# A change to a kernel

A Trainium2 kernel in raw Bass. Each change is traced through the code before it is run; then its result is given, and at the end why.

## The kernel

This version passes the check below. Parts that the changes do not touch are left out, as marked.

~~~python
from contextlib import ExitStack
import concourse.bass as bass
from concourse import mybir
F32 = mybir.dt.float32
I32 = mybir.dt.int32
BF16 = mybir.dt.bfloat16
ALU = mybir.AluOpType
ACT = mybir.ActivationFunctionType
AX = mybir.AxisListType
P = 128
NEG = -9.0e15
# ... lines 12 to 18 stand in the diff
def scope(nc, ctx):
    def sb(name, shape, dt=F32):
        return ctx.enter_context(nc.sbuf_tensor(name, shape, dt))
    def ps(name, shape, dt=F32):
        return ctx.enter_context(nc.psum_tensor(name, shape, dt))
    def sem(name):
        return ctx.enter_context(nc.semaphore(name))
    return sb, ps, sem
def any_row_flag(eng, w, flag, regs):
# ... lines 28 to 36 left out
    eng.reg_add(flag, regs[0], regs[1])
    eng.reg_add(flag, flag, regs[2])
    eng.reg_add(flag, flag, regs[3])
# ... lines 40 to 46 stand in the diff
        return w["cand_work"][:, 0:n_seg * 8]
    def each(*ops):
        for w in works:
            for op in ops:
                op(w)
        eng.drain()
    each(lambda w: eng.tensor_tensor(w["theta1"][:, :], w["theta"][:, :], w["above0"][:, :], ALU.subtract),
# ... lines 54 to 73 stand in the diff
    each(lambda w: eng.scalar_tensor_tensor(w["hit8"][:, :], w["run8"][:, :], w["theta1"][:, :],
                                            w["top8"][:, :], ALU.is_ge, ALU.mult))
    each(lambda w: eng.tensor_reduce(w["value"][:, :], w["hit8"][:, :], AX.X, ALU.max))
    each(lambda w: eng.tensor_tensor(w["value"][:, :], w["value"][:, :], w["top8"][:, 7:8], ALU.max))
# ... lines 78 to 97 left out
def next_round(eng, w, e, n_seg, seg):
    eng.scalar_tensor_tensor(w["work"][:, 0:e.shape[1]], e, w["cut"][:, :], e, ALU.is_lt, ALU.mult,
                             accum_out=w["below"][:, :])
    eng.drain()
    segment_tops(eng, w["work"], e.shape[1], w["cand"], seg)
    eng.tensor_tensor(w["above0"][:, :], w["total"][:, :], w["below"][:, :], ALU.subtract)
    eng.tensor_copy(w["was_known"][:, :], w["known"][:, :])
    eng.drain()
# ... lines 106 to 112 stand in the diff
    eng.copy_predicated(w["cut"][:, :], w["moves"][:, :].bitcast(I32), w["bound"][:, :])
    eng.copy_predicated(w["above_cut"][:, :], w["moves"][:, :].bitcast(I32), w["above"][:, :])
    eng.drain()
    set_flags(eng, [w])
def tie_round(eng, w, src):
# ... lines 118 to 121 left out
    eng.match_replace(out=w["work"][:, :], in_to_replace=w["hit8"][:, :], in_values=src, imm_value=BIG_E)
    eng.scalar_tensor_tensor(w["left"][:, :], w["cut"][:, :], -8.0, w["left"][:, :], ALU.mult, ALU.add)
# ... lines 124 to 135 stand in the diff
    eng.drain()
    set_flags(eng, works)
def while_over(eng, flag, least, times, body):
# ... lines 139 to 173 left out
def work_buffers(sb, width, seg):
    n_seg = width // seg
# ... lines 176 to 178 left out
    works = []
    for k in range(2):
        w = dict(shared)
# ... lines 182 to 188 stand in the diff
        for n in ("total", "theta", "theta1", "above0", "above", "above_cut", "bound", "value", "tau", "best",
                  "cut", "up", "many", "known", "was_known", "stays", "moves", "below", "left", "kept",
                  "mass_hi"):
# ... lines 192 to 194 left out
def layer0(nc, d, dims, H, ident):
    N, NP, T = dims
    PAIRS = T // 2
    CH = 512
    SEG = (128, 64)
    SEGS = [-(-NP // g) for g in SEG]
    NC = -(-NP // CH)
# ... lines 202 to 206 left out
    with ExitStack() as ctx:
        sb, ps, sem = scope(nc, ctx)
# ... lines 209 to 212 left out
        adj = [sb(f"adj{i}", [P, NP]) for i in range(2)]
# ... lines 214 to 216 left out
        works = work_buffers(sb, NP, 64)
# ... lines 218 to 225 left out
        gate = sb("gate", [P, 1])
        cand_raw = [sb(f"cand_raw{i}", [P, NP // 64, 8]) for i in range(2)]
        rowmax = [sb(f"rowmax{i}", [P, 1]) for i in range(2)]
        negmax = [sb(f"negmax{i}", [P, 1]) for i in range(2)]
# ... lines 230 to 238 left out
        tr = [ps(f"tr{i}", [P, CH]) for i in range(2)]
# ... lines 240 to 243 left out
        loaded = sem("l0_loaded")
        consts = sem("l0_consts")
        adj_loaded = [sem(f"l0_adj_loaded{i}") for i in range(2)]
# ... lines 247 to 261 left out
        inv_ready = sem("l0_inv_ready")
# ... lines 263 to 273 left out
        def seq(step, p, slot):
            return (p + step * PAIRS) * 2 + slot
        def chunk(step, p, slot, c):
            return step * STEP_CH + PROJ + (p * 2 + slot) * NC + c
        with nc.Block() as block:
# ... lines 279 to 338 left out
                    def pair(p, last):
                        add_self(p, 0)
                        add_self(p, 1)
                        if not last:
                            give_q(p + 1, 0)
                            give_q(p + 1, 1)
                        give_rows(p, 0)
                        give_rows(p, 1)
                        give_attended(p, 0)
                        give_attended(p, 1)
# ... lines 349 to 369 left out
                    def logits(p, k):
                        eng.wait_ge(qs_ready, seq(step, p, k) + 1)
                        for c in range(NC):
                            n = chunk(step, p, k, c)
                            b = chunk(step, 0, k, c) % 2
                            sl = cols(c, N)
                            eng.wait_ge(lg_free, n + 1)
                            eng.matmul(lg[b][:, 0:sl.stop - sl.start], qs[k][:, :], kT[:, sl],
                                       start=True, stop=True).then_inc(lg_ready, 1)
                        eng.drain()
                        eng.sem_inc(qs_free, 1)
# ... lines 381 to 432 left out
                    def pair(p, last):
                        rows(p, 0)
                        rows(p, 1)
                        if not last:
                            logits(p + 1, 0)
                            logits(p + 1, 1)
                        rows_transposed(p, 0)
                        rows_transposed(p, 1)
                        for k in range(2):
                            attend(p, k)
                            update(p, k)
# ... lines 444 to 511 left out
                    def pair(p, last):
                        exps(p, 0)
                        exps(p, 1)
                        copy_rows(p, 0)
                        copy_rows(p, 1)
                        if not last:
                            copy_logits(p + 1, 0)
                            copy_logits(p + 1, 1)
                        copy_rows_transposed(p, 0)
                        copy_rows_transposed(p, 1)
                        copy_attended(p, 0)
                        copy_attended(p, 1)
# ... lines 524 to 535 left out
            def _(eng):
# ... lines 537 to 546 left out
                for step in range(2):
                    with eng.Fori(0, PAIRS) as p:
                        for k in range(2):
# ... lines 550 to 553 left out
                            eng.tensor_reduce(rowmax[k][:, :], cand_raw[k][:, 0:SEGS[step], 0], AX.X, ALU.max)
                            eng.drain()
# ... lines 556 to 564 stand in the diff
                            if k == 0:
                                for r in range(2):
                                    eng.wait_ge(sum_ready, seq(step, p, r) + 1)
                                    eng.reciprocal(inv_sum[r][:, :], rawR[r][:, P:P + 1]).then_inc(inv_ready, 1)
def layernorm_rows(eng, x, sq, stat, rstd, std_ready, var_ready, turn, T):
# ... lines 570 to 581 left out
    eng.tensor_scalar(stat[:, :], stat[:, :], 1.0 / P, EPS, ALU.mult, ALU.add).then_inc(var_ready, 1)
# ... lines 583 to 591 left out
def normalize(nc, d, dims, H):
    N, NP, T = dims
    with ExitStack() as ctx:
        sb, ps, sem = scope(nc, ctx)
        X = sb("ln_x", [P, T, P])
# ... lines 597 to 601 left out
        loaded, var_ready, std_ready = sem("ln_loaded"), sem("ln_var_ready"), sem("ln_std_ready")
        with nc.Block() as block:
            @block.sync
            def _(eng):
                eng.dma_start(X[:, :, :], d["x_rows"]).then_inc(loaded, 16)
                eng.dma_start(g[:, :], d["ln_g"].partition_broadcast(P)).then_inc(loaded, 16)
                eng.dma_start(b[:, :], d["ln_b"].partition_broadcast(P)).then_inc(loaded, 16)
            @block.scalar
            def _(eng):
                roots(eng, stat, std_ready, var_ready, 2)
            @block.vector
            def _(eng):
                def over_tiles(v):
                    return v[:, :].unsqueeze(1).to_broadcast([P, T, P])
                layernorm_rows(eng, H, sq, stat, rstd, std_ready, var_ready, 1, T)
                eng.wait_ge(loaded, 48)
                eng.tensor_tensor(H[:, :, :], H[:, :, :], over_tiles(g), ALU.mult)
                eng.drain()
                eng.tensor_tensor(H[:, :, :], H[:, :, :], over_tiles(b), ALU.add)
                eng.drain()
# ... lines 622 to 634 stand in the diff
        dblock = [sb(f"dblock{i}", [P, P]) for i in range(2)]
        dsum = [sb(f"dsum{i}", [P, 1]) for i in range(2)]
        WT = sb("gat_WT_s", [P, HEADS, P])
        av = sb("gat_a_s", [P, HEADS, 2])
        V = sb("V", [P, 3, HEADS])
# ... lines 640 to 642 left out
        ones = sb("ones_bf", [P, 1], BF16)
        raw = sb("raw_e", [P, T, 18])
        esum = sb("esum", [P, T, 6])
        tp = [ps(f"g_tp{i}", [P, 512]) for i in range(2)]
# ... lines 647 to 651 left out
        loaded = sem("g_loaded")
        adj_loaded = [sem(f"g_adj_loaded{i}") for i in range(2)]
        adj_free = sem("g_adj_free")
        mask_free = sem("g_mask_free")
        ones_ready = sem("g_ones_ready")
        hT_turned, hT_ready = sem("g_hT_turned"), sem("g_hT_ready")
# ... lines 658 to 660 left out
        sums_ready, sums_copied = sem("g_sums_ready"), sem("g_sums_copied")
        NC = -(-T // 4)
        with nc.Block() as block:
            @block.sync
            def _(eng):
                eng.dma_start(WT[:, :, :], d["gat_WT"]).then_inc(loaded, 16)
                eng.dma_start(av[:, :, :], d["gat_a"]).then_inc(loaded, 16)
                with eng.Fori(0, PAIRS) as p:
                    for k in range(2):
# ... lines 670 to 675 stand in the diff
                eng.sem_inc(mask_free, 2)
                for c in range(NC):
                    if c >= 2:
                        eng.wait_ge(hT_ready, c - 1)
                    for j in range(4 * c, min(4 * c + 4, T)):
                        mm = eng.transpose(tp[c % 2][:, (j % 4) * P:(j % 4 + 1) * P], H[:, j, :], ident[:, :])
                    mm.then_inc(hT_turned, 1)
                eng.wait_ge(loaded, 32)
                for h in range(HEADS):
                    mm = eng.matmul(vp[:, h, :], WT[:, h, :], av[:, h, :], start=True, stop=True)
                mm.then_inc(v_summed, 1)
                eng.wait_ge(hT_ready, NC)
# ... lines 688 to 691 left out
                mm.then_inc(y_summed, 1)
                eng.wait_ge(y_ready, 1)
                eng.wait_ge(ones_ready, 1)
                def tile(p, k):
                    t = p * 2 + k
                    eng.wait_ge(mask_ready, t + 1)
                    eng.wait_ge(sums_copied, t + 1)
# ... lines 699 to 734 left out
            def _(eng):
# ... lines 736 to 739 left out
                mm.then_inc(v_ready, 1)
# ... lines 741 to 752 left out
                with eng.Fori(0, PAIRS) as p:
                    for k in range(2):
                        t = p * 2 + k
                        eng.wait_ge(adj_loaded[k], (p + 1) * 16)
# ... lines 757 to 768 left out
                eng.wait_ge(sums_copied, T + 1)
# ... lines 770 to 774 left out
def attention(nc, d, dims, H, ident, epm, negs, gsT):
    N, NP, T = dims
    HEADS = 3
    PAIRS = T // 2
    NC = -(-NP // 512)
    with ExitStack() as ctx:
        sb, ps, sem = scope(nc, ctx)
# ... lines 782 to 797 stand in the diff
             "flag_max": sb("a_flag_max", [P, 1]), "flag_int": sb("a_flag_int", [P, 1], I32)}
        tr = [ps(f"a_tr{i}", [P, 512]) for i in range(2)]
        acc = ps("a_acc", [P, P])
        rt = ps("a_rt", [P, P])
        sup = ps("a_sup", [P, P])
        loaded = sem("a_loaded")
        adj_loaded = [sem(f"a_adj_loaded{i}") for i in range(2)]
        adj_free = sem("a_adj_free")
        prob_free = sem("a_prob_free")
        eb_turned, eb_ready = sem("a_eb_turned"), sem("a_eb_ready")
        diag_out = sem("a_diag_out")
        logit_ready = sem("a_logit_ready")
        exp_ready = sem("a_exp_ready")
        inv_ready = sem("a_inv_ready")
# ... lines 812 to 814 left out
        pT_free = sem("a_pT_free")
        acc_ready = sem("a_acc_ready")
        rows_ready = sem("a_rows_ready")
        rt_ready = sem("a_rt_ready")
        rowsT_ready = sem("a_rowsT_ready")
        sup_ready = sem("a_sup_ready")
# ... lines 821 to 828 stand in the diff
                eng.dma_start(W[:, :, :], d["gat_W"]).then_inc(loaded, 16)
                with eng.Fori(0, PAIRS) as p:
                    for k in range(2):
                        eng.wait_ge(adj_free, p * 2 + k + 1)
                        eng.dma_start(adj[k][:, :], d["adj"][bass.ds((p * 2 + k) * P, P), :])\
# ... lines 834 to 840 stand in the diff
                    h, c = g // NC, g % NC
                    if g >= 2:
                        eng.wait_ge(eb_ready, g - 1)
                    for j in range(4 * c, min(4 * c + 4, T)):
                        mm = eng.transpose(tr[g % 2][:, (j % 4) * P:(j % 4 + 1) * P],
                                           epm[:, j, h:h + 1].to_broadcast([P, P]), ident[:, :])
# ... lines 847 to 891 stand in the diff
                    eng.sem_inc(copied, 1)
                for g in range(2 * HEADS * NC):
                    h, c = g // NC, g % NC
                    n = min(512, NP - c * 512)
                    eng.wait_ge(eb_turned, g + 1)
# ... lines 897 to 953 stand in the diff
            @block.vector
            def _(eng):
                flag = eng.alloc_register("negative_flag")
                regs = [eng.alloc_register(f"neg_group{q}") for q in range(4)]
                eng.memset(w["flags"][:, :], 0.0)
                eng.drain()
# ... lines 960 to 1003 stand in the diff
        bh = [sb(f"bh{g}", [1, 3 * P]) for g in range(2)]
        ones = sb("ones_row", [1, P])
        O = sb("O", [P, T, P])
# ... lines 1007 to 1029 stand in the diff
                for g, name in enumerate(("edge", "node")):
                    eng.dma_start(Wi[g][:, :], d[f"{name}_WihT"]).then_inc(loaded, 16)
# ... lines 1032 to 1037 stand in the diff
                   .then_inc(stored, 16)
                if N % P:
                    eng.dma_start(d["out"][whole * P:N, :], H[0:N % P, whole, :]).then_inc(stored, 16)
                eng.wait_ge(stored, 32 if N % P else 16)
# ... lines 1042 to 1122 stand in the diff
                eng.drain()
                layernorm_rows(eng, H, sq, stat, rstd, std_ready, var_ready, 1, T)
                eng.sem_inc(normed, 1)
def program(nc, d, dims):
    N, NP, T = dims
    with ExitStack() as ctx:
        sb, ps, sem = scope(nc, ctx)
        H = sb("H", [P, T, P])
        ident = sb("ident", [P, P])
# ... lines 1132 to 1144 stand in the diff
    import numpy as np
    import concourse.bacc as bacc
    from concourse.bass_utils import run_bass_kernel_spmd
    c = np.ascontiguousarray
    N, D = x.shape
    T = -(-N // P)
    T += T % 2
    NP = T * P
    rows = np.concatenate([x] + [x[-1:]] * (NP - N), axis=0)
# ... lines 1154 to 1169 left out
    }
    arrays = {f"in_{name}": c(a) for name, a in arrays.items()}
# ... lines 1172 to 1177 stand in the diff
    return r.results[0]["out_rows"]
~~~

## The check

Each version is built for the chip and then run in the instruction-level simulator with its race detector on. The run must end, and the outputs must be finite and agree with the reference within bounds. A version can fail by a data race, a semaphore race, a deadlock, NaN or inf, wrong values, a read of memory that it has not written, or a refusal by the build. The simulator fills memory that was never written with NaN and refuses most reads of bytes that still belong to an earlier tile.

## Change 1, to the kernel above

~~~diff
--- before.py
+++ after.py
@@ -12,7 +12,7 @@
 EPS = 1e-5
 TOP_P = 0.9
 BIG_E = 4.0
-HALVINGS = 10
+HALVINGS = (6, 8)
 LOW_BITS = 0x37C00000
 FIRST_STEP = 1 << 26
 OPEN = 16
@@ -40,7 +40,7 @@
 def segment_tops(eng, src, width, cand, seg):
     for n in range(-(-width // seg)):
         eng.max(cand[:, n, :], src[:, n * seg:min((n + 1) * seg, width)])
-def solve(eng, works, n_seg):
+def solve(eng, works, n_seg, halvings):
     def cand(w):
         return w["cand"][:, 0:n_seg, :].rearrange("p a b -> p (a b)")
     def scratch(w):
@@ -54,20 +54,20 @@
          lambda w: eng.memset(w["mid"][:, :], LOW_BITS + FIRST_STEP),
          lambda w: eng.tensor_reduce(w["tau"][:, :], w["cand"][:, 0:n_seg, 7], AX.X, ALU.max))
     step = FIRST_STEP
-    for n in range(HALVINGS):
+    for n in range(halvings):
         each(lambda w: eng.scalar_tensor_tensor(scratch(w), cand(w), w["mid"][:, :].bitcast(F32), cand(w),
                                                 ALU.is_ge, ALU.mult, accum_out=w["mass"][:, n:n + 1]))
         each(lambda w: eng.tensor_scalar(w["up"][:, :], w["mass"][:, n:n + 1], w["theta1"][:, :], float(step),
                                          ALU.is_ge, ALU.mult))
-        back = -step // 2 if n + 1 < HALVINGS else 0
+        back = -step // 2 if n + 1 < halvings else 0
         each(lambda w: eng.scalar_tensor_tensor(w["mid"][:, :], w["up"][:, :], float(back), w["mid"][:, :],
                                                 ALU.add, ALU.add))
         step //= 2
-    each(lambda w: eng.scalar_tensor_tensor(w["mass"][:, :], w["mass"][:, :], w["theta1"][:, :], w["mass"][:, :],
-                                            ALU.is_lt, ALU.mult),
+    each(lambda w: eng.scalar_tensor_tensor(w["mass"][:, 0:halvings], w["mass"][:, 0:halvings], w["theta1"][:, :],
+                                            w["mass"][:, 0:halvings], ALU.is_lt, ALU.mult),
          lambda w: eng.scalar_tensor_tensor(scratch(w), cand(w), w["mid"][:, :].bitcast(F32), cand(w),
                                             ALU.is_lt, ALU.mult))
-    each(lambda w: eng.tensor_reduce(w["mass_hi"][:, :], w["mass"][:, :], AX.X, ALU.max),
+    each(lambda w: eng.tensor_reduce(w["mass_hi"][:, :], w["mass"][:, 0:halvings], AX.X, ALU.max),
          lambda w: eng.max(w["top8"][:, :], scratch(w)))
     each(lambda w: eng.tensor_tensor_scan(w["run8"][:, :], w["top8"][:, :], w["zero8"][:, :],
                                           w["mass_hi"][:, :], ALU.add, ALU.add))
@@ -106,7 +106,7 @@
     eng.tensor_tensor(w["stays"][:, :], w["above0"][:, :], w["theta"][:, :], ALU.is_ge)
     eng.drain()
     eng.tensor_tensor(w["stays"][:, :], w["stays"][:, :], w["was_known"][:, :], ALU.max)
-    solve(eng, [w], n_seg)
+    solve(eng, [w], n_seg, max(HALVINGS))
     eng.tensor_scalar(w["moves"][:, :], w["stays"][:, :], 0.5, None, ALU.is_lt)
     eng.tensor_tensor(w["known"][:, :], w["known"][:, :], w["stays"][:, :], ALU.max)
     eng.drain()
@@ -124,12 +124,12 @@
     eng.drain()
 def more_ties(eng, w):
     eng.tensor_scalar(w["flags"][:, 0:1], w["left"][:, :], 0.0, None, ALU.is_gt)
-def start_search(eng, works):
+def start_search(eng, works, n_seg, halvings):
     for w in works:
         eng.tensor_scalar(w["theta"][:, :], w["total"][:, :], TOP_P, None, ALU.mult)
         eng.memset(w["above0"][:, :], 0.0)
     eng.drain()
-    solve(eng, works, works[0]["n_seg"])
+    solve(eng, works, n_seg, halvings)
     for w in works:
         eng.tensor_copy(w["cut"][:, :], w["bound"][:, :])
         eng.tensor_copy(w["above_cut"][:, :], w["above"][:, :])
@@ -182,7 +182,7 @@
         w["flags"] = sb(f"flags{k}", [P, 32])
         w["cand"] = sb(f"cand{k}", [P, n_seg, 8])
         w["cand_work"] = w["work"][:, k * n_seg * 8:(k + 1) * n_seg * 8]
-        w["mass"] = sb(f"mass{k}", [P, HALVINGS])
+        w["mass"] = sb(f"mass{k}", [P, max(HALVINGS)])
         w["mid"] = sb(f"mid{k}", [P, 1], I32)
         for n in ("top8", "run8", "hit8"):
             w[n] = sb(f"{n}_{k}", [P, 8])
@@ -556,9 +556,7 @@
                             eng.tensor_scalar(negmax[k][:, :], rowmax[k][:, :], -1.0, None, ALU.mult)\
                                .then_inc(negmax_ready, 1)
                         eng.wait_ge(e_ready, seq(step, p, 1) + 1)
-                        for w in works:
-                            w["n_seg"] = SEGS[step]
-                        start_search(eng, works)
+                        start_search(eng, works, SEGS[step], HALVINGS[step])
                         for k in range(2):
                             top_p_select(eng, works[k], e[k][:, :], NP, N, flag, regs)
                             eng.reciprocal(inv_kept[k][:, :], works[k]["kept"][:, :]).then_inc(w_ready, 1)
@@ -622,13 +620,15 @@
                 eng.tensor_tensor(H[:, :, :], H[:, :, :], X[:, :, :], ALU.add)
                 eng.drain()
                 layernorm_rows(eng, H, sq, stat, rstd, std_ready, var_ready, 2, T)
-def graph_sums(nc, d, dims, H, ident, diag, nsT, epm, negs):
+def graph_sums(nc, d, dims, H, ident, diag, epm, negs):
     N, NP, T = dims
     HEADS = 3
     PAIRS = T // 2
     with ExitStack() as ctx:
         sb, ps, sem = scope(nc, ctx)
         hT = sb("hT", [P, NP])
+        nsT = sb("nsT", [P, NP])
+        stored = sem("g_stored")
         adj = [sb(f"g_adj{i}", [P, NP]) for i in range(2)]
         pos = [sb(f"pos{i}", [P, NP], BF16) for i in range(2)]
         neg = [sb(f"neg{i}", [P, NP], BF16) for i in range(2)]
@@ -670,6 +670,9 @@
                         eng.wait_ge(adj_free, p * 2 + k + 1)
                         eng.dma_start(adj[k][:, :], d["adjT"][bass.ds((p * 2 + k) * P, P), :])\
                            .then_inc(adj_loaded[k], 16)
+                eng.wait_ge(sums_copied, T + 1)
+                eng.dma_start(d["nsT"], nsT[:, :]).then_inc(stored, 16)
+                eng.wait_ge(stored, 16)
             @block.tensor
             def _(eng):
                 eng.sem_inc(adj_free, 2)
@@ -782,16 +785,16 @@
         EB = sb("EB", [P, 2 * HEADS, NP])
         adj = [sb(f"a_adj{i}", [P, NP]) for i in range(2)]
         off = sb("off", [P, NP])
-        alt = sb("alt", [P, NP])
-        prob = [sb(f"prob{i}", [P, NP]) for i in range(2)]
+        negmask = sb("negmask", [P, NP], mybir.dt.uint8)
+        prob = [sb(f"prob{i}", [P, NP]) for i in range(HEADS)]
         pT = [sb(f"pT{i}", [P, 512]) for i in range(2)]
         W = sb("gat_W_s", [P, HEADS, P])
         dblock = sb("a_dblock", [P, P])
-        mx = sb("a_mx", [P, 1])
+        mx = [sb(f"a_mx{i}", [P, 1]) for i in range(HEADS)]
         gate = sb("a_gate", [P, 1])
-        negmax = [sb(f"a_negmax{i}", [P, 1]) for i in range(2)]
-        den = [sb(f"a_den{i}", [P, 1]) for i in range(2)]
-        inv = [sb(f"a_inv{i}", [P, 1]) for i in range(2)]
+        negmax = [sb(f"a_negmax{i}", [P, 1]) for i in range(HEADS)]
+        den = [sb(f"a_den{i}", [P, 1]) for i in range(HEADS)]
+        inv = [sb(f"a_inv{i}", [P, 1]) for i in range(HEADS)]
         rows = sb("a_rows", [P, P])
         rowsT = sb("a_rowsT", [P, HEADS, P])
         w = {"flags": sb("a_flags", [P, 32]), "flags_t": sb("a_flags_t", [P, 32]),
@@ -821,8 +824,8 @@
         sup_copied = sem("a_sup_copied")
         def seq(p, k, h):
             return (p * 2 + k) * HEADS + h
-        def slot(k, h):
-            return (k * HEADS + h) % 2
+        def ring(k, h, c):
+            return ((k * HEADS + h) * NC + c) % 2
         with nc.Block() as block:
             @block.sync
             def _(eng):
@@ -834,7 +837,7 @@
                            .then_inc(adj_loaded[k], 16)
             @block.tensor
             def _(eng):
-                eng.sem_inc(prob_free, 2)
+                eng.sem_inc(prob_free, 3)
                 eng.sem_inc(pT_free, 2)
                 eng.sem_inc(sup_ready, 1)
                 for g in range(2 * HEADS * NC):
@@ -847,45 +850,55 @@
                     mm.then_inc(eb_turned, 1)
                 eng.wait_ge(eb_ready, 2 * HEADS * NC)
                 eng.wait_ge(loaded, 16)
-                def head(p, k, h):
+                def finish(p, k, h):
                     q = seq(p, k, h)
-                    b = slot(k, h)
+                    eng.wait_ge(rows_ready, q + 2)
+                    eng.wait_ge(rowsT_ready, q + 1)
+                    eng.transpose(rt[:, :], rows[:, :], ident[:, :]).then_inc(rt_ready, 1)
+                    if h == HEADS - 1:
+                        eng.wait_ge(rowsT_ready, q + 2)
+                        eng.wait_ge(sup_copied, p * 2 + k + 1)
+                        for g in range(HEADS):
+                            mm = eng.matmul(sup[:, :], W[:, g, :], rowsT[:, g, :],
+                                            start=(g == 0), stop=(g == HEADS - 1))
+                        mm.then_inc(sup_ready, 1)
+                def head(p, k, h, before):
+                    q = seq(p, k, h)
                     eng.wait_ge(weight_ready, q + 1)
                     def turn(c):
                         for j in range(4 * c, min(4 * c + 4, T)):
-                            mm = eng.transpose(tr[(b * NC + c) % 2][:, (j % 4) * P:(j % 4 + 1) * P],
-                                               prob[b][:, j * P:(j + 1) * P], ident[:, :])
+                            mm = eng.transpose(tr[ring(k, h, c)][:, (j % 4) * P:(j % 4 + 1) * P],
+                                               prob[h][:, j * P:(j + 1) * P], ident[:, :])
                         mm.then_inc(tr_ready, 1)
                     turn(0)
                     for c in range(NC):
                         if c + 1 < NC:
                             turn(c + 1)
-                        if c + 2 == NC:
-                            eng.drain()
-                            eng.sem_inc(prob_free, 1)
+                        if c == 3 and before is not None:
+                            finish(*before)
                         eng.wait_ge(pT_ready, q * NC + c + 1)
                         if c == 0:
                             eng.wait_ge(rows_ready, q + 1)
                         for j in range(4 * c, min(4 * c + 4, T)):
-                            mm = eng.matmul(acc[:, :], pT[(b * NC + c) % 2][:, (j % 4) * P:(j % 4 + 1) * P],
+                            mm = eng.matmul(acc[:, :], pT[ring(k, h, c)][:, (j % 4) * P:(j % 4 + 1) * P],
                                             H[:, j, :], start=(j == 0), stop=(j == T - 1))
+                            if c + 2 == NC and j == 4 * c:
+                                mm.then_inc(prob_free, 1)
                         if c == NC - 1:
                             mm.then_inc(acc_ready, 1)
-                        eng.drain()
-                        eng.sem_inc(pT_free, 1)
-                    eng.wait_ge(rows_ready, q + 2)
-                    eng.wait_ge(rowsT_ready, q + 1)
-                    eng.transpose(rt[:, :], rows[:, :], ident[:, :]).then_inc(rt_ready, 1)
-                with eng.Fori(0, PAIRS) as p:
+                            eng.drain()
+                            eng.sem_inc(pT_free, 1)
+                        else:
+                            mm.then_inc(pT_free, 1)
+                def pair(p, before):
                     for k in range(2):
                         for h in range(HEADS):
-                            head(p, k, h)
-                        eng.wait_ge(rowsT_ready, seq(p, k, HEADS - 1) + 2)
-                        eng.wait_ge(sup_copied, p * 2 + k + 1)
-                        for h in range(HEADS):
-                            mm = eng.matmul(sup[:, :], W[:, h, :], rowsT[:, h, :],
-                                            start=(h == 0), stop=(h == HEADS - 1))
-                        mm.then_inc(sup_ready, 1)
+                            head(p, k, h, before)
+                            before = (p, k, h)
+                pair(0, None)
+                with eng.Fori(1, PAIRS) as p:
+                    pair(p, (p - 1, 1, HEADS - 1))
+                finish(PAIRS - 1, 1, HEADS - 1)
             @block.scalar
             def _(eng):
                 for copied in (rows_ready, rowsT_ready, sup_copied):
@@ -897,57 +910,61 @@
                     eng.activation(EB[:, h, c * 512:c * 512 + n], tr[g % 2][:, 0:n], ACT.Copy)\
                        .then_inc(eb_ready, 1)
                 def exp(p, k, h):
-                    b = slot(k, h)
                     eng.wait_ge(logit_ready, seq(p, k, h) + 1)
-                    eng.activation(prob[b][:, :], prob[b][:, :], ACT.Exp, bias=negmax[b][:, :],
-                                   accum_out=den[b][:, :])
+                    eng.activation(prob[h][:, :], prob[h][:, :], ACT.Exp, bias=negmax[h][:, :],
+                                   accum_out=den[h][:, :])
                     eng.drain()
                     eng.sem_inc(exp_ready, 1)
-                def copies(p, k, h):
-                    b = slot(k, h)
+                def finish(p, k, h):
+                    q = seq(p, k, h)
+                    t = p * 2 + k
+                    eng.wait_ge(rt_ready, q + 1)
+                    if h == 0:
+                        eng.wait_ge(sup_ready, t + 1)
+                    eng.activation(rowsT[:, h, :], rt[:, :], ACT.Copy).then_inc(rowsT_ready, 1)
+                    if h == HEADS - 1:
+                        eng.wait_ge(sup_ready, t + 2)
+                        eng.activation(gsT[:, bass.ds(t * P, P)], sup[:, :], ACT.Copy, scale=1.0 / HEADS)
+                        eng.drain()
+                        eng.sem_inc(sup_copied, 1)
+                def copies(p, k, h, before):
                     q = seq(p, k, h)
                     for c in range(NC):
                         n = min(512, NP - c * 512)
                         eng.wait_ge(tr_ready, q * NC + c + 1)
                         eng.wait_ge(pT_free, q * NC + c + 1)
-                        eng.activation(pT[(b * NC + c) % 2][:, 0:n], tr[(b * NC + c) % 2][:, 0:n], ACT.Copy)\
+                        eng.activation(pT[ring(k, h, c)][:, 0:n], tr[ring(k, h, c)][:, 0:n], ACT.Copy)\
                            .then_inc(pT_ready, 1)
+                        if c == 4 and before is not None:
+                            finish(*before)
                     eng.wait_ge(acc_ready, q + 1)
                     eng.wait_ge(inv_ready, q + 1)
-                    eng.activation(rows[:, :], acc[:, :], ACT.Copy, scale=inv[b][:, :]).then_inc(rows_ready, 1)
-                    eng.wait_ge(rt_ready, q + 1)
-                    if h == 0:
-                        eng.wait_ge(sup_ready, p * 2 + k + 1)
-                    eng.activation(rowsT[:, h, :], rt[:, :], ACT.Copy).then_inc(rowsT_ready, 1)
-                def support(p, k):
-                    t = p * 2 + k
-                    eng.wait_ge(sup_ready, t + 2)
-                    eng.activation(gsT[:, bass.ds(t * P, P)], sup[:, :], ACT.Copy, scale=1.0 / HEADS)
-                    eng.drain()
-                    eng.sem_inc(sup_copied, 1)
+                    eng.activation(rows[:, :], acc[:, :], ACT.Copy, scale=inv[h][:, :]).then_inc(rows_ready, 1)
                 order = [(k, h) for k in range(2) for h in range(HEADS)]
-                def pair(p, last):
+                AHEAD = 2
+                def pair(p, before, last):
                     for n, (k, h) in enumerate(order):
-                        if n + 1 < len(order):
-                            exp(p, *order[n + 1])
+                        copies(p, k, h, before)
+                        before = (p, k, h)
+                        if n + AHEAD < len(order):
+                            exp(p, *order[n + AHEAD])
                         elif not last:
-                            exp(p + 1, 0, 0)
-                        copies(p, k, h)
-                        if h == HEADS - 1:
-                            support(p, k)
-                exp(0, 0, 0)
-                with eng.Fori(0, PAIRS - 1) as p:
-                    pair(p, False)
-                pair(PAIRS - 1, True)
+                            exp(p + 1, *order[n + AHEAD - len(order)])
+                for n in range(AHEAD):
+                    exp(0, *order[n])
+                pair(0, None, False)
+                with eng.Fori(1, PAIRS - 1) as p:
+                    pair(p, (p - 1, 1, HEADS - 1), False)
+                pair(PAIRS - 1, (PAIRS - 2, 1, HEADS - 1), True)
+                finish(PAIRS - 1, 1, HEADS - 1)
             @block.gpsimd
             def _(eng):
                 eng.sem_inc(adj_free, 2)
                 with eng.Fori(0, PAIRS) as p:
                     for k in range(2):
                         for h in range(HEADS):
-                            b = slot(k, h)
                             eng.wait_ge(exp_ready, seq(p, k, h) + 1)
-                            eng.tensor_tensor(prob[b][:, :], prob[b][:, :], adj[k][:, :], ALU.mult)
+                            eng.tensor_tensor(prob[h][:, :], prob[h][:, :], adj[k][:, :], ALU.mult)
                             eng.drain()
                             eng.sem_inc(weight_ready, 1)
                         eng.sem_inc(adj_free, 1)
@@ -960,44 +977,53 @@
                 eng.tensor_reduce(w["flags"][:, 0:1], negs[:, :], AX.X, ALU.max)
                 any_row_flag(eng, w, flag, regs)
                 eng.wait_ge(eb_ready, 2 * HEADS * NC)
-                with eng.Fori(0, PAIRS) as p:
+                def without_diagonal(p, k):
+                    eng.wait_ge(adj_loaded[k], (p + 1) * 16)
+                    block_ = adj[k][:, bass.ds((p * 2 + k) * P, P)]
+                    eng.tensor_tensor(dblock[:, :], block_, ident[:, :], ALU.mult)
+                    eng.drain()
+                    eng.tensor_tensor(block_, block_, dblock[:, :], ALU.subtract)
+                    eng.drain()
+                    eng.tensor_scalar(off[:, :], adj[k][:, :], 0.0, NEG, ALU.is_le, ALU.mult)
+                    eng.drain()
+                def logits(p, k, h):
+                    eng.wait_ge(prob_free, seq(p, k, h) + 1)
+                    eng.memset(gate[:, :], 0.0)
+                    eng.tensor_tensor_reduce(prob[h][:, :], off[:, :], EB[:, h, :], 1.0, -3.0e38,
+                                             ALU.add, ALU.max, mx[h][:, :])
+                    eng.drain()
+                    with eng.If(eng.snap(flag) > 0):
+                        eng.tensor_scalar(negmask[:, :], adj[k][:, :], 0.0, None, ALU.is_lt)
+                        eng.drain()
+                        eng.copy_predicated(prob[h][:, :], negmask[:, :], EB[:, HEADS + h, :])
+                        eng.drain()
+                        eng.tensor_reduce(mx[h][:, :], prob[h][:, :], AX.X, ALU.max)
+                        eng.drain()
+                    eng.tensor_scalar(negmax[h][:, :], mx[h][:, :], -1.0, None, ALU.mult)\
+                       .then_inc(logit_ready, 1)
+                def inverse(p, k, h):
+                    eng.wait_ge(exp_ready, seq(p, k, h) + 1)
+                    eng.reciprocal(inv[h][:, :], den[h][:, :]).then_inc(inv_ready, 1)
+                def pair(p, before):
                     for k in range(2):
-                        t = p * 2 + k
-                        eng.wait_ge(adj_loaded[k], (p + 1) * 16)
-                        block_ = adj[k][:, bass.ds(t * P, P)]
-                        eng.tensor_tensor(dblock[:, :], block_, ident[:, :], ALU.mult)
-                        eng.drain()
-                        eng.tensor_tensor(block_, block_, dblock[:, :], ALU.subtract)
-                        eng.drain()
                         for h in range(HEADS):
-                            q = seq(p, k, h)
-                            b = slot(k, h)
                             if h == 0:
-                                eng.tensor_scalar(off[:, :], adj[k][:, :], 0.0, NEG, ALU.is_le, ALU.mult)
-                                eng.drain()
-                            eng.wait_ge(prob_free, q + 1)
-                            eng.memset(gate[:, :], 0.0)
-                            eng.tensor_tensor_reduce(prob[b][:, :], off[:, :], EB[:, h, :], 1.0, -3.0e38,
-                                                     ALU.add, ALU.max, mx[:, :])
-                            eng.drain()
-                            with eng.If(eng.snap(flag) > 0):
-                                eng.tensor_scalar(alt[:, :], adj[k][:, :], 0.0, NEG, ALU.is_ge, ALU.mult)
-                                eng.drain()
-                                eng.tensor_tensor(alt[:, :], alt[:, :], EB[:, HEADS + h, :], ALU.add)
-                                eng.drain()
-                                eng.tensor_tensor(prob[b][:, :], prob[b][:, :], alt[:, :], ALU.max)
-                                eng.drain()
-                                eng.tensor_reduce(mx[:, :], prob[b][:, :], AX.X, ALU.max)
-                                eng.drain()
-                            eng.tensor_scalar(negmax[b][:, :], mx[:, :], -1.0, None, ALU.mult)\
-                               .then_inc(logit_ready, 1)
-                            eng.wait_ge(exp_ready, q + 1)
-                            eng.reciprocal(inv[b][:, :], den[b][:, :]).then_inc(inv_ready, 1)
-def gates_and_output(nc, d, dims, H, ident, diag, nsT, gsT):
+                                without_diagonal(p, k)
+                            logits(p, k, h)
+                            if before is not None:
+                                inverse(*before)
+                            before = (p, k, h)
+                pair(0, None)
+                with eng.Fori(1, PAIRS) as p:
+                    pair(p, (p - 1, 1, HEADS - 1))
+                inverse(PAIRS - 1, 1, HEADS - 1)
+def gates_and_output(nc, d, dims, H, ident, diag, gsT):
     N, NP, T = dims
     PAIRS = T // 2
+    G = 4
     with ExitStack() as ctx:
         sb, ps, sem = scope(nc, ctx)
+        nsT = sb("o_nsT", [P, NP])
         Wi = [sb(f"Wi{g}", [P, 3 * P]) for g in range(2)]
         Wh = [sb(f"Wh{g}", [P, 3 * P]) for g in range(2)]
         bi = [sb(f"bi{g}", [1, 3 * P]) for g in range(2)]
@@ -1007,23 +1033,31 @@
         sq = sb("o_sq", [P, T, P])
         stat = sb("o_stat", [P, T])
         rstd = sb("o_rstd", [P, T])
-        h = [sb(f"h_tile{k}", [P, P]) for k in range(2)]
-        sT = [[sb(f"sT{g}{k}", [P, P]) for k in range(2)] for g in range(2)]
-        hTt = [sb(f"hT_tile{k}", [P, P]) for k in range(2)]
-        rz = [sb(f"rz{g}", [P, 2 * P]) for g in range(2)]
-        cand = [sb(f"new{g}", [P, P]) for g in range(2)]
-        nn = [sb(f"nn{g}", [P, P]) for g in range(2)]
-        mix = [sb(f"mix{g}", [P, P]) for g in range(2)]
-        tp = ps("o_tp", [P, P])
-        gp = [ps(f"o_gp{g}", [P, 4 * P]) for g in range(2)]
+        h = [sb(f"h_pair{b}", [P, 2, P]) for b in range(2)]
+        sT = [[sb(f"sT{g}{b}", [P, 2, P]) for b in range(2)] for g in range(2)]
+        hTt = sb("hT_pair", [P, 2, P])
+        rz = sb("rz", [P, G, 2 * P])
+        arg = sb("new_arg", [P, G, P])
+        new = sb("new_gate", [P, G, P])
+        mix = sb("mix", [P, G, P])
+        tp = ps("o_tp", [P, 2, P])
+        gp = ps("o_gp", [P, G, 4 * P])
         loaded, ones_ready = sem("o_loaded"), sem("o_ones_ready")
-        tiles_ready, tiles_free = sem("o_tiles_ready"), sem("o_tiles_free")
+        tiles_ready = sem("o_tiles_ready")
+        tiles_free = sem("o_tiles_free")
         tp_ready, hT_ready = sem("o_tp_ready"), sem("o_hT_ready")
-        gates_summed, gates_used = sem("o_gates_summed"), sem("o_gates_used")
-        rz_ready, cand_ready, nn_ready, mixed = (sem("o_rz_ready"), sem("o_cand_ready"),
-                                                 sem("o_nn_ready"), sem("o_mixed"))
+        gates_summed = sem("o_gates_summed")
+        gates_used = sem("o_gates_used")
+        rz_ready, arg_ready, new_ready = sem("o_rz_ready"), sem("o_arg_ready"), sem("o_new_ready")
+        mixed = sem("o_mixed")
         var_ready, std_ready = sem("o_var_ready"), sem("o_std_ready")
         normed, stored = sem("o_normed"), sem("o_stored")
+        def in_pairs(make, eng):
+            with eng.Fori(0, PAIRS // 2) as pp:
+                make(pp * 2, 0)
+                make(pp * 2 + 1, 1)
+            if PAIRS % 2:
+                make(PAIRS - 1, (PAIRS - 1) % 2)
         with nc.Block() as block:
             @block.sync
             def _(eng):
@@ -1032,6 +1066,7 @@
                     eng.dma_start(Wh[g][:, :], d[f"{name}_WhhT"]).then_inc(loaded, 16)
                     eng.dma_start(bi[g][:, :], d[f"{name}_bih"]).then_inc(loaded, 16)
                     eng.dma_start(bh[g][:, :], d[f"{name}_bhh"]).then_inc(loaded, 16)
+                eng.dma_start(nsT[:, :], d["nsT"]).then_inc(loaded, 16)
                 eng.wait_ge(normed, 1)
                 whole = N // P
                 eng.dma_start(d["out"][0:whole * P, :].rearrange("(t p) d -> p t d", p=P), H[:, 0:whole, :])\
@@ -1042,81 +1077,81 @@
             @block.gpsimd
             def _(eng):
                 eng.sem_inc(tiles_free, 2)
-                with eng.Fori(0, PAIRS) as p:
+                eng.wait_ge(loaded, 16 * 9)
+                def give(p, b):
+                    eng.wait_ge(tiles_free, p + 1)
+                    eng.tensor_copy(h[b][:, :, :], H[:, bass.ds(p * 2, 2), :])
+                    eng.tensor_copy(sT[0][b][:, :, :].rearrange("p a b -> p (a b)"), nsT[:, bass.ds(p * 2 * P, 2 * P)])
+                    eng.tensor_copy(sT[1][b][:, :, :].rearrange("p a b -> p (a b)"), gsT[:, bass.ds(p * 2 * P, 2 * P)])
+                    eng.drain()
+                    eng.sem_inc(tiles_ready, 1)
+                in_pairs(give, eng)
+            @block.tensor
+            def _(eng):
+                eng.wait_ge(loaded, 16 * 9)
+                eng.wait_ge(ones_ready, 1)
+                def sums(p, b):
+                    eng.wait_ge(tiles_ready, p + 1)
                     for k in range(2):
-                        t = p * 2 + k
-                        eng.wait_ge(tiles_free, t + 1)
-                        eng.tensor_copy(h[k][:, :], H[:, bass.ds(t, 1), :].rearrange("p a b -> p (a b)"))
-                        eng.tensor_copy(sT[0][k][:, :], nsT[:, bass.ds(t * P, P)])
-                        eng.tensor_copy(sT[1][k][:, :], gsT[:, bass.ds(t * P, P)])
-                        eng.drain()
-                        eng.sem_inc(tiles_ready, 1)
-            @block.tensor
-            def _(eng):
-                eng.wait_ge(loaded, 16 * 8)
-                eng.wait_ge(ones_ready, 1)
-                with eng.Fori(0, PAIRS) as p:
+                        mm = eng.transpose(tp[:, k, :], h[b][:, k, :], ident[:, :])
+                    mm.then_inc(tp_ready, 1)
+                    eng.wait_ge(gates_used, p + 1)
+                    RZ, NN = slice(0, 2 * P), slice(2 * P, 3 * P)
+                    eng.wait_ge(hT_ready, p + 1)
                     for k in range(2):
-                        t = p * 2 + k
-                        eng.wait_ge(tiles_ready, t + 1)
-                        eng.transpose(tp[:, :], h[k][:, :], ident[:, :]).then_inc(tp_ready, 1)
-                        eng.wait_ge(hT_ready, t + 1)
                         for g in range(2):
-                            eng.wait_ge(gates_used, t * 2 + g + 1)
-                            rzp, inp, hnp = gp[g][:, 0:2 * P], gp[g][:, 2 * P:3 * P], gp[g][:, 3 * P:4 * P]
-                            RZ, NN = slice(0, 2 * P), slice(2 * P, 3 * P)
-                            eng.matmul(rzp, sT[g][k][:, :], Wi[g][:, RZ], start=True, stop=False)
-                            eng.matmul(rzp, hTt[k][:, :], Wh[g][:, RZ], start=False, stop=False)
+                            out = gp[:, k * 2 + g, :]
+                            rzp, inp, hnp = out[:, 0:2 * P], out[:, 2 * P:3 * P], out[:, 3 * P:4 * P]
+                            eng.matmul(rzp, sT[g][b][:, k, :], Wi[g][:, RZ], start=True, stop=False)
+                            eng.matmul(rzp, hTt[:, k, :], Wh[g][:, RZ], start=False, stop=False)
                             eng.matmul(rzp, ones[:, :], bi[g][:, RZ], start=False, stop=False)
                             eng.matmul(rzp, ones[:, :], bh[g][:, RZ], start=False, stop=True)
-                            eng.matmul(inp, sT[g][k][:, :], Wi[g][:, NN], start=True, stop=False)
+                            eng.matmul(inp, sT[g][b][:, k, :], Wi[g][:, NN], start=True, stop=False)
                             eng.matmul(inp, ones[:, :], bi[g][:, NN], start=False, stop=True)
-                            eng.matmul(hnp, hTt[k][:, :], Wh[g][:, NN], start=True, stop=False)
-                            eng.matmul(hnp, ones[:, :], bh[g][:, NN], start=False, stop=True)\
-                               .then_inc(gates_summed, 1)
+                            eng.matmul(hnp, hTt[:, k, :], Wh[g][:, NN], start=True, stop=False)
+                            mm = eng.matmul(hnp, ones[:, :], bh[g][:, NN], start=False, stop=True)
+                    mm.then_inc(gates_summed, 1)
+                in_pairs(sums, eng)
             @block.scalar
             def _(eng):
-                with eng.Fori(0, PAIRS) as p:
-                    for k in range(2):
-                        t = p * 2 + k
-                        eng.wait_ge(tp_ready, t + 1)
-                        eng.activation(hTt[k][:, :], tp[:, :], ACT.Copy).then_inc(hT_ready, 1)
-                        for g in range(2):
-                            eng.wait_ge(gates_summed, t * 2 + g + 1)
-                            eng.wait_ge(mixed, t + 1)
-                            eng.activation(rz[g][:, :], gp[g][:, 0:2 * P], ACT.Sigmoid).then_inc(rz_ready, 1)
-                            eng.wait_ge(cand_ready, t * 2 + g + 1)
-                            eng.activation(nn[g][:, :], cand[g][:, :], ACT.Tanh).then_inc(nn_ready, 1)
+                def gates(p, b):
+                    eng.wait_ge(tp_ready, p + 1)
+                    eng.activation(hTt[:, :, :], tp[:, :, :], ACT.Copy).then_inc(hT_ready, 1)
+                    eng.wait_ge(gates_summed, p + 1)
+                    eng.wait_ge(mixed, p + 1)
+                    eng.activation(rz[:, :, :], gp[:, :, 0:2 * P], ACT.Sigmoid).then_inc(rz_ready, 1)
+                    eng.wait_ge(arg_ready, p + 1)
+                    eng.activation(new[:, :, :], arg[:, :, :], ACT.Sigmoid, scale=2.0).then_inc(new_ready, 1)
+                in_pairs(gates, eng)
                 roots(eng, stat, std_ready, var_ready, 1)
             @block.vector
             def _(eng):
                 eng.memset(ones[:, :], 1.0).then_inc(ones_ready, 1)
                 eng.sem_inc(gates_used, 1)
                 eng.sem_inc(mixed, 1)
-                with eng.Fori(0, PAIRS) as p:
-                    for k in range(2):
-                        t = p * 2 + k
-                        for g in range(2):
-                            eng.wait_ge(rz_ready, t * 2 + g + 1)
-                            eng.tensor_tensor(cand[g][:, :], rz[g][:, 0:P], gp[g][:, 3 * P:4 * P], ALU.mult)
-                            eng.drain()
-                            eng.tensor_tensor(cand[g][:, :], cand[g][:, :], gp[g][:, 2 * P:3 * P], ALU.add)
-                            eng.drain()
-                            eng.sem_inc(cand_ready, 1)
-                            eng.sem_inc(gates_used, 1)
-                        for g in range(2):
-                            eng.wait_ge(nn_ready, t * 2 + g + 1)
-                            eng.tensor_tensor(mix[g][:, :], h[k][:, :], nn[g][:, :], ALU.subtract)
-                            eng.drain()
-                            eng.tensor_tensor(mix[g][:, :], mix[g][:, :], rz[g][:, P:2 * P], ALU.mult)
-                            eng.drain()
-                            eng.tensor_tensor(mix[g][:, :], mix[g][:, :], nn[g][:, :], ALU.add)
-                            eng.drain()
-                        eng.tensor_tensor(O[:, bass.ds(t, 1), :], mix[0][:, :].unsqueeze(1),
-                                          mix[1][:, :].unsqueeze(1), ALU.add)
-                        eng.drain()
-                        eng.sem_inc(mixed, 1)
-                        eng.sem_inc(tiles_free, 1)
+                def states(p, b):
+                    eng.wait_ge(rz_ready, p + 1)
+                    eng.tensor_tensor(arg[:, :, :], rz[:, :, 0:P], gp[:, :, 3 * P:4 * P], ALU.mult)
+                    eng.drain()
+                    eng.tensor_tensor(arg[:, :, :], arg[:, :, :], gp[:, :, 2 * P:3 * P], ALU.add)
+                    eng.drain()
+                    eng.sem_inc(arg_ready, 1)
+                    eng.sem_inc(gates_used, 1)
+                    eng.wait_ge(new_ready, p + 1)
+                    eng.tensor_scalar(new[:, :, :], new[:, :, :], 2.0, -1.0, ALU.mult, ALU.add)
+                    eng.drain()
+                    for g in range(2):
+                        eng.tensor_tensor(mix[:, g:G:2, :], h[b][:, :, :], new[:, g:G:2, :], ALU.subtract)
+                    eng.drain()
+                    eng.tensor_tensor(mix[:, :, :], mix[:, :, :], rz[:, :, P:2 * P], ALU.mult)
+                    eng.drain()
+                    eng.tensor_tensor(mix[:, :, :], mix[:, :, :], new[:, :, :], ALU.add)
+                    eng.drain()
+                    eng.tensor_tensor(O[:, bass.ds(p * 2, 2), :], mix[:, 0:G:2, :], mix[:, 1:G:2, :], ALU.add)
+                    eng.drain()
+                    eng.sem_inc(mixed, 1)
+                    eng.sem_inc(tiles_free, 1)
+                in_pairs(states, eng)
                 eng.tensor_tensor(O[:, :, :], O[:, :, :], diag[:, :].unsqueeze(2).to_broadcast([P, T, P]), ALU.mult)
                 eng.drain()
                 eng.tensor_tensor(H[:, :, :], H[:, :, :], O[:, :, :], ALU.add)
@@ -1132,13 +1167,12 @@
         layer0(nc, d, dims, H, ident)
         normalize(nc, d, dims, H)
         diag = sb("diag", [P, T])
-        nsT = sb("nsT", [P, NP])
         epm = sb("epm", [P, T, 6])
         negs = sb("negs", [P, T])
-        graph_sums(nc, d, dims, H, ident, diag, nsT, epm, negs)
+        graph_sums(nc, d, dims, H, ident, diag, epm, negs)
         gsT = sb("gsT", [P, NP])
         attention(nc, d, dims, H, ident, epm, negs, gsT)
-        gates_and_output(nc, d, dims, H, ident, diag, nsT, gsT)
+        gates_and_output(nc, d, dims, H, ident, diag, gsT)
 def kernel(x, adj, L0_gnn_W1, L0_gnn_W2, L0_gnn_W3, L0_gnn_U1, L0_gnn_U2, L0_gnn_ln_g, L0_gnn_ln_b,
            L1_gnn_gat_W, L1_gnn_gat_a, L1_gnn_edge_Wih, L1_gnn_edge_Whh, L1_gnn_edge_bih, L1_gnn_edge_bhh,
            L1_gnn_node_Wih, L1_gnn_node_Whh, L1_gnn_node_bih, L1_gnn_node_bhh):
@@ -1172,6 +1206,7 @@
     nc = bacc.Bacc("TRN2", target_bir_lowering=False, num_devices=1)
     d = {name[3:]: nc.dram_tensor(name, a.shape, F32, kind="ExternalInput").ap() for name, a in arrays.items()}
     d["x_rows"] = d["x_rows"].rearrange("(t p) d -> p t d", p=P)
+    d["nsT"] = nc.dram_tensor("nsT_scratch", (P, NP), F32, kind="Internal").ap()
     d["out"] = nc.dram_tensor("out_rows", (N, D), F32, kind="ExternalOutput").ap()
     program(nc, d, (N, NP, T))
     r = run_bass_kernel_spmd(nc, [arrays], core_ids=[0])
~~~

### Trace

1. Hunks in order.
- `HALVINGS` becomes (6, 8); `solve`, `next_round` and `start_search` take `halvings`; `mass` is [P, 8], sliced `0:halvings`; layer0 passes `SEGS[step]` and drops `w["n_seg"] = SEGS[step]`.
- `graph_sums`: local `nsT`, semaphore `g_stored`, store to DRAM `d["nsT"]` after `sums_copied`.
- `attention`: `prob`, `mx`, `negmax`, `den`, `inv` become three slots; uint8 `negmask`; `ring`; `prob_free` starts at 3; `finish` on tensor and scalar, and `inverse` on vector, are deferred one head; exp runs two heads ahead; `prob_free` and `pT_free` ride on matmuls.
- `gates_and_output`: pairs of tiles; `gp` is [P, 4, 512]; `nsT` is reloaded, `loaded` reaches 144; Tanh becomes Sigmoid.
- `program` and `kernel`: new arguments, DRAM scratch.

2. `mass`: columns `0:halvings` are written through `accum_out=w["mass"][:, n:n + 1]` and only those columns are read afterwards. Fewer halvings coarsen `mid`; the later rounds that absorb this are in left-out lines.

3. Is `w["n_seg"]` still needed? The diff deletes its only printed writer. `top_p_select(eng, works[k], e[k][:, :], NP, N, flag, regs)` is unchanged and gets no segment count, yet `next_round(eng, w, e, n_seg, seg)` needs one. The body of `top_p_select` and the `shared` dictionary are left out, so this stays open.

4. `nsT` store. The sync queue waits `sums_copied >= T + 1`, the same count at which the vector block's printed last wait stands. Whether that count covers the final write of `nsT` is decided in left-out lines. `eng.wait_ge(stored, 16)` holds the block until the store lands. The reload makes nine DMAs, 2×4+1, and the only SBUF reader, gpsimd, waits `loaded >= 16 * 9`.

5. Attention, liveness, with q = seq.
- Vector: logits(0), logits(1), inverse(0), logits(2), inverse(1), logits(3).
- Scalar: exp(0), exp(1), copies(0), exp(2), copies(1), exp(3).
- logits(0..2) pass on the initial 3. logits(3) needs `prob_free >= 4`, raised in head(0).
- copies(0) needs `inv_ready >= 1`, so inverse(0), so exp(0): met. copies(q) needs inverse(q), which follows logits(q+1), which needs head(q-2): already past.
- exp(q+2) needs logits(q+2), which follows inverse(q) and needs head(q-1). No cycle.
- `finish` hooks sit at `c == 3` and `c == 4`, so NC >= 5 is required; NP is not printed. With a smaller NC the hooks would never run and the last `finish` would hang.
- Tensor finish(q-1) at c = 3 waits `rows_ready >= q + 1` (end of copies(q-1)) and `rowsT_ready >= q` (scalar finish(q-2), inside copies(q-1)): both earlier.
- For h = 2 it then waits `rowsT_ready >= q + 1`, from scalar finish(q-1) after copy c = 4 of head q. That copy needs `tr_ready >= q*NC + 5`; `turn(4)` is issued at c = 3 before `finish`. It also needs `pT_free >= q*NC + 5`: initial 2 plus q*NC plus the matmuls of c = 0, 1, 2 gives exactly q*NC + 5. Met with no margin.
- Last head: scalar writes `rows`, tensor transposes, scalar copies `rowsT`, tensor sums `sup`, scalar copies. The run ends.

6. `prob[h]` reuse. logits(q+3) waits `prob_free >= q + 4`, raised by the first matmul of chunk NC-2 in head q. `turn(NC-1)` is issued just before it. The Trainium skill, "TensorE: Matmul & The Clock Gate", states that matmuls end in program order and that a transpose is a matmul, so all reads of `prob[h]` are complete. exp(q) and the gpsimd multiply precede those transposes through `weight_ready`. That matmul carries only one increment, because j = 4c is not the last of a four-block chunk.

7. `negmax`, `den`, `inv`.
- `negmax[h]` is rewritten in logits(q+3), after head(q), hence after exp(q).
- `den[h]` is rewritten by exp(q+3), issued after copies(q+1), which waited `inv_ready >= q + 2`; inverse(q) is counted in that.
- `inv[h]` is rewritten by inverse(q+3), which waits `exp_ready >= q + 4`. exp(q+3) comes after copies(q) on scalar and ends in `drain()` before its increment, so the read of `inv[h]` is finished.

8. `rows`, `acc`, `rt`, `rowsT`, `sup`, `tr`.
- `rows` for q is written after scalar finish(q-1) waited `rt_ready >= q`, so the transpose has read the old rows.
- `acc` is restarted after `rows_ready >= q + 1`.
- `rt` is rewritten after `rowsT_ready >= q + 1`.
- `rowsT[:, 0]` of tile t waits `sup_ready >= t + 1`; slots 1 and 2 follow that wait on the same queue.
- `sup` waits `sup_copied >= t + 1`.
- `ring` alternates across heads, and 6·NC is even, so also across pairs. `turn(c+1)` overwrites the bank of chunk c-1, whose `pT_ready` was waited one trip before. `turn(1)` of the next head reuses the bank of the last chunk, waited at the end of the head.

9. `adj[k]`. Vector reads it in `without_diagonal` and, under the flag, in logits; all precede `logit_ready` of the tile's h = 2, then exp, then the gpsimd multiply, drain and `adj_free`. The gpsimd read follows the diagonal removal by the same chain. `off` is rewritten after the drain inside logits. `negmask` is written before its read and is an integer mask in SBUF. Value: where adj < 0 the old maximum picked `EB[:, HEADS + h]`, and the predicated copy does the same.

10. SBUF in attention: one more `prob` replaces `alt`, `negmask` adds NP bytes, and the long-lived `nsT` leaves, a net fall of about 3·NP bytes.

11. Gates, PSUM. `gp` is four rows of 2 KiB, one bank each, plus `tp` at 1 KiB. `tp` is allocated first; if `gp` began at 1 KiB, rows would straddle banks, but the old `gp[g]` of 2 KiB followed a 512-byte `tp`, and placement is the allocator's, not printed. In each bank the three groups run one after another, so `start=True` clears bits only of finished groups.

12. Gates, ordering.
- `gates_used` starts at 1; sums(p) waits p + 1, raised after vector's drained reads of `gp`, which follow `rz_ready`. Scalar and vector never read `gp` together.
- `tp` for p+1: scalar's copy of p was waited by `hT_ready >= p + 1`.
- `hTt` for p+1 is written after scalar waited `gates_summed >= p + 1`, carried by the last matmul.
- `rz` and `new` for p are written after `mixed >= p + 1`; `arg` is rewritten after vector waited `new_ready` of p-1.
- `h[b]`, `sT` for p+2 wait `tiles_free >= p + 3`, raised at the end of states(p), which is downstream of sums(p).
- Values: 2·sigmoid(2x) − 1 = tanh(x). Slot k*2+g makes `g:G:2` the two tiles of gate g, matching `h[b]`; `0:G:2` plus `1:G:2` sums the gates per tile. Each vector op has at most one PSUM input.

13. Weighing. No printed line yields a race, hang or wrong value. Open points lie in unseen lines: the reader of `w["n_seg"]`, the writer of `nsT` against `sums_copied`, NC >= 5, and the coarser search. The riskiest new access is the rewrite of `prob[h]`, closed by `mm.then_inc(prob_free, 1)` following `turn(c + 1)`. The forecast is a pass.

Verdict before the run: it passes the check (chance of passing: 57 in 100).

### Result

The version passed the check.

## Why change 1 passed

A near version failed with a data race:

~~~text
RaceCondition: Single-core race (core 0)
WRITE(a_mx) without proper synchronization with prior op READ(a_mx) which is DVE instruction #9413, but this WRITE is only synchronized with DVE instructions through #9412.
Prior Instruction I-8369 : DVE TensorScalarPtr out=[dt.float32@a_negmax0_set:[[1, 128], [1, 1]]] in=[dt.float32@a_mx_set:[[1, 128], [1, 1]], -1] op0=AluOpType.mult reverse0=False op1=AluOpType.bypass reverse1=False apply_transpose=False is_tensor_scalar_addr=False is_scalar_tensor_tensor=False is_tensor_tensor_scan=False negate_second_output=False  update:S[a_logit_ready]++1
[cut]
~~~

From that version to this one:

~~~diff
--- before.py
+++ after.py
@@ -791,5 +791,5 @@
         W = sb("gat_W_s", [P, HEADS, P])
         dblock = sb("a_dblock", [P, P])
-        mx = sb("a_mx", [P, 1])
+        mx = [sb(f"a_mx{i}", [P, 1]) for i in range(HEADS)]
         gate = sb("a_gate", [P, 1])
         negmax = [sb(f"a_negmax{i}", [P, 1]) for i in range(HEADS)]
@@ -991,5 +991,5 @@
                     eng.memset(gate[:, :], 0.0)
                     eng.tensor_tensor_reduce(prob[h][:, :], off[:, :], EB[:, h, :], 1.0, -3.0e38,
-                                             ALU.add, ALU.max, mx[:, :])
+                                             ALU.add, ALU.max, mx[h][:, :])
                     eng.drain()
                     with eng.If(eng.snap(flag) > 0):
@@ -998,7 +998,7 @@
                         eng.copy_predicated(prob[h][:, :], negmask[:, :], EB[:, HEADS + h, :])
                         eng.drain()
-                        eng.tensor_reduce(mx[:, :], prob[h][:, :], AX.X, ALU.max)
-                        eng.drain()
-                    eng.tensor_scalar(negmax[h][:, :], mx[:, :], -1.0, None, ALU.mult)\
+                        eng.tensor_reduce(mx[h][:, :], prob[h][:, :], AX.X, ALU.max)
+                        eng.drain()
+                    eng.tensor_scalar(negmax[h][:, :], mx[h][:, :], -1.0, None, ALU.mult)\
                        .then_inc(logit_ready, 1)
                 def inverse(p, k, h):
~~~

The weakest place is the row maximum `mx` in the vector block of `attention`. `logits` ends with `eng.tensor_scalar(negmax[h][:, :], mx[h][:, :], -1.0, None, ALU.mult)`, a read with no drain behind it. Before the change one `mx` was enough: `eng.wait_ge(exp_ready, q + 1)` came next, and that exp had waited on the read's `logit_ready` increment. The change defers this wait by one head. After logits(q), `inverse` waits for exp(q-1) only, and `prob_free >= q + 2` reaches back only to head(q-2).

The near version kept one `a_mx`. Its message names the read (I-8369, DVE instruction #9413, writing `a_negmax0`) and a write synchronized only through #9412, which fits a drain just ahead of the read. The write's text is cut; it is likely the next head's `tensor_tensor_reduce`.

With `mx = [sb(f"a_mx{i}", [P, 1]) for i in range(HEADS)]`, logits(q+1) writes another buffer. `mx[h]` is next written in logits(q+3), behind the `eng.drain()` of logits(q+1) and behind `prob_free >= q + 4`, which follows exp(q).

The rule comes from the message, for compute instructions of the vector engine: a write after a read on the same engine needs a wait or drain that covers the read. The Trainium skill, "VectorE: DVE Perf Modes", measures stale data for read-after-write; it does not say this for write-after-read. The effect on a chip is not run.

The trace in hindsight. The forecast was right. Two side remarks are false, and neither touches the verdict. Step 1 says `next_round` takes `halvings`; its signature is unchanged and it passes `max(HALVINGS)` to `solve`. Step 5 says that with a smaller NC the hooks would never run; at NC = 4 the tensor hook at `c == 3` would run, and the hang would come at its second call, on `rowsT_ready`, not at the last `finish`. Steps 5 to 8 decided it, and their counts hold, including `pT_free` at 2 + q*NC + 3. The gap is `mx`: step 1 lists it, step 7 tests `negmax`, `den` and `inv` but skips it, and no step notes that deferring the `exp_ready` wait removed what protected a single `mx`. Step 13 ranked `prob[h]` riskiest. Steps 2, 3 and 4 rested on left-out lines, step 5 on an unprinted NC, step 11 on allocator placement. For these inputs in the simulator, the pass settles NC >= 5, the dropped `w["n_seg"]`, the `nsT` store, the placement of `gp` and the coarser search.

To carry over. When a change defers a wait by one trip of a loop, list each small buffer that the same engine reads and then rewrites in the next trip. For each, find the drain, wait or extra slot that now separates the read from the rewrite.
